# A change to a kernel

A Trainium2 kernel in raw Bass. Each change is traced through the code before it is run; then its result is given, and at the end why.

## The inputs

From the reference program:

~~~python
kernel_name = 'mk_perceiver_d1_seqx_r8_22f2fb'
~~~

The reference program's inputs, by name, type and shape:

~~~text
x: float32 [4, 128, 128]
ctx_1024: float32 [4, 2048, 128]
mask_Bx1xSxS2_if1: int32 [4, 1, 128, 2048]
L0_xattn_Wq: float32 [128, 128]
L0_xattn_bq: float32 [128]
L0_xattn_Wk: float32 [128, 128]
L0_xattn_bk: float32 [128]
L0_xattn_Wv: float32 [128, 128]
L0_xattn_bv: float32 [128]
L0_xattn_Wo: float32 [128, 128]
L0_xattn_bo: float32 [128]
L0_attn_wq: float32 [128, 128]
L0_attn_bq: float32 [128]
L0_attn_wk: float32 [128, 128]
L0_attn_bk: float32 [128]
L0_attn_wv: float32 [128, 128]
L0_attn_bv: float32 [128]
L0_ffn_W_exp: float32 [128, 512]
L0_ffn_b_exp: float32 [512]
L0_ffn_up_weights: float32 [9, 256, 2, 2]
L0_ffn_up_bias: float32 [512]
L0_ffn_down_weights: float32 [9, 256, 2, 2]
L0_ffn_W_con: float32 [512, 128]
L0_ffn_b_con: float32 [128]
L0_ffn_down_bias: float32 [128]
~~~

## The kernel

This version passes the check below. Parts that the changes do not touch are left out, as marked.

~~~python
from contextlib import ExitStack
import concourse.bass as bass
from concourse import mybir
F32 = mybir.dt.float32
BF16 = mybir.dt.bfloat16
I32 = mybir.dt.int32
ALU = mybir.AluOpType
ACT = mybir.ActivationFunctionType
AX = mybir.AxisListType
EPS = 1e-5
Q_PART = (0, 1, 2, 0, 1, 0)
K_PART = (0, 0, 0, 1, 1, 2)
SLOTS = len(Q_PART)
def perceiver_block(nc, x, ctx, mask, w_q, w_k, w_v, w_o, a_wqT, a_wkT, a_wvT, w_exp, b_exp, w_up,
                    up_bias, w_down, w_conT, bias_cols, bias_rows, out, q_scratch, q_full, row_scratch):
    B, S, D = x.shape
    KEYS = ctx.shape[1]
    H, DK = 16, 8
    KT = KEYS // 128
    PAIRS = H // 2
    G = B * PAIRS
    STEPS = KT // 2
    CHUNKS = KEYS // 512
# ... lines 24 to 26 left out
    ROWS = 16 * SLOTS
    MROWS = 3
    assert S == 128 and D == 128 and STEPS == 8 and CHUNKS == 4 and HB == 4
    with ExitStack() as es:
# ... lines 31 to 36 left out
        x_sb = sb("x_sb", [128, B, D])
# ... lines 38 to 50 left out
        identb = sb("identb", [128, 128], BF16)
# ... lines 52 to 62 left out
        kstack = sb("kstack", [128, 2, PAIRS, KEYS], BF16)
        qstack = sb("qstack", [128, B, PAIRS, 2 * S], BF16)
# ... lines 65 to 69 left out
        probs = sb("probs", [128, 4, 512])
        oT = sb("oT", [128, 2, S])
        osum = sb("osum", [128, 2, PAIRS, 2, DK + 1])
        rsum = sb("rsum", [128, 2, PAIRS, 2])
        att = sb("att", [128, D])
        attT = sb("attT", [128, S])
        x1 = sb("x1", [128, D])
        x1v = sb("x1v", [128, D])
        t_stats = sb("t_stats", [128, 6])
        t_mom = sb("t_mom", [128, 2])
# ... lines 80 to 93 left out
        f_h = probs
# ... lines 95 to 118 left out
        ps_a = psum("ps_a", [128, 2, 512])
        ps_b = psum("ps_b", [128, 3, 512])
        ps_o = psum("ps_o", [128, 2, 512])
        ps_m = psum("ps_m", [128, 512])
        in_x, in_x1, in_wq, in_wk, in_wv, in_rows, in_tail = map(sem, ("in_x", "in_x1", "in_wq", "in_wk", "in_wv", "in_rows", "in_tail"))
# ... lines 124 to 128 left out
        k_in = [sem(f"k_in{p}") for p in range(PAIRS)]
# ... lines 130 to 138 left out
        ctxT_ps, ctxT_ready, k_ps, k1_ready, k2_ready, k3_ready, v_ps, v_ready = map(
            sem, ("ctxT_ps", "ctxT_ready", "k_ps", "k1_ready", "k2_ready", "k3_ready", "v_ps", "v_ready"))
        a_ps, a_max, b_ps, p_ready, pv_done = map(sem, ("a_ps", "a_max", "b_ps", "p_ready", "pv_done"))
        negmax_ready, mparts_ready, m_ps, m_ready = map(sem, ("negmax_ready", "mparts_ready", "m_ps", "m_ready"))
        oT_ready, o_ps, osum_ready, att_ready, o_clear = map(sem, ("oT_ready", "o_ps", "osum_ready", "att_ready", "o_clear"))
        tail_ps, tail_sb, t_var, t_rs, t_xn_ready, s_max_ready, row_sums = map(
            sem, ("tail_ps", "tail_sb", "t_var", "t_rs", "t_xn_ready", "s_max_ready", "row_sums"))
        up_ready, up_b_ready, down_ready, up_ps, up_bps, up_bcol_ready, gelu_ready, dn_tps, w_dn_ready, dn_ps, y_ready = map(
            sem, ("up_ready", "up_b_ready", "down_ready", "up_ps", "up_bps", "up_bcol_ready", "gelu_ready",
                  "dn_tps", "w_dn_ready", "dn_ps", "y_ready"))
# ... lines 149 to 155 left out
        def chain_of(eng, s):
            n = [0]
            def link(ins, wait=True):
                n[0] += 1
                ins.then_inc(s, 1)
                if wait:
                    eng.wait_ge(s, n[0])
            return link
        LAG = 2
        AHEAD = 2
# ... lines 166 to 184 stand in the diff
            kind, b, what, c = task
            if kind == "flag":
                return low_read, 1
            if kind == "ffn":
                return (up_bcol_ready if what == "bias" else w_dn_ready), 1
            if kind == "prep":
                if what == "k" and b >= B:
# ... lines 192 to 214 stand in the diff
            if p < PAIRS - 2:
                return k_in[p], 16 * SLOTS * (b + 1)
            return (k_in[p], 16 * SLOTS * b) if b else (k_in_pool[p - PAIRS + 2], 16 * SLOTS)
        FFN_PHASES = ((0, B - 1), (B - 1, B))
        DOWN_BANK = (ps_o[:, 0, :], ps_o[:, 1, :], ps_a[:, 1, :], ps_m[:])
        def up_bank(j):
            return ps_b[:, j, :] if j < 3 else ps_a[:, 0, :]
        def g_bank(c):
            return ps_a[:, c, :] if c < 2 else ps_b[:, c - 2, :]
        def masked(eng):
            eng.wait_ge(flag_ready, 1)
            return eng.If(eng.value_load(flag[:], min_val=0, max_val=1) == 1)
        block = es.enter_context(nc.Block())
        @block.sync
        def _(sp):
# ... lines 230 to 242 stand in the diff
                sp.dma_start(kstack[ROWS:ROWS + MROWS, buf, :, :].bitcast(F32),
                             ones_rows[:].unsqueeze(1).broadcast_to([MROWS, PAIRS, KEYS // 2])).then_inc(ones_in, 16)
            def load_q(b):
                for s in range(SLOTS):
                    sp.dma_start(qstack[16 * s:16 * s + 16, b, :, :],
                                 q_scratch[:, Q_PART[s], b, :].rearrange("(p r) c -> r p c", r=16)).then_inc(q_in[b], 16)
            def load_k(b, p, slots=range(SLOTS)):
                for s in slots:
                    sp.dma_start(kstack[16 * s:16 * s + 16, b % 2, p, :],
                                 kparts[16 * p:16 * p + 16, K_PART[s], :]).then_inc(k_in[p], 16)
            def load_ctx(b, c):
                sp.wait_ge(ctxT_ps, CHUNKS * (b - 1) + c + 1)
                sp.dma_start(ctx_sb[:, 4 * c:4 * c + 4, :],
                             ctx[b % B, 512 * c:512 * c + 512, :].rearrange("(t k) d -> k t d", k=128)).then_inc(in_ctx[c], 16)
            sp.wait_ge(qpair_ready, 2)
            sp.dma_start(q_scratch[:, :, 0, :], qpair[:, :, 0, :, :].rearrange("p i h s -> p i (h s)")).then_inc(q_out0, 16)
            sp.wait_ge(q_out0, 16)
            load_q(0)
            sp.wait_ge(k1_ready, CHUNKS)
            load_k(0, 0, range(0, 3))
            sp.wait_ge(k2_ready, CHUNKS)
            load_k(0, 0, range(3, 5))
            sp.wait_ge(k3_ready, CHUNKS)
            load_k(0, 0, range(5, 6))
# ... lines 267 to 278 stand in the diff
            for dst, src in ((wo_sb, w_o), (aq_sb, a_wqT), (ak_sb, a_wkT), (av_sb, a_wvT)):
                sp.dma_start(dst[:], src).then_inc(in_tail, 16)
            for b in range(1, B):
                if b + 1 < B:
                    for c in range(CHUNKS):
                        load_ctx(b + 1, c)
                sp.wait_ge(k3_ready, CHUNKS * (b + 1))
                for p in range(PAIRS):
                    if b >= 2:
                        sp.wait_ge(b_ps, STEPS * ((b - 2) * PAIRS + p + 1))
                    load_k(b, p)
            def store(turn):
                for b in range(B):
                    sp.wait_ge(y_ready, B * turn + b + 1)
                    sp.dma_start(out[b], y_sb[:, b, :]).then_inc(y_out, 16)
                sp.wait_ge(y_out, 16 * B * (turn + 1))
            store(0)
            with masked(sp):
                sp.dma_start(g_q, q_full).then_inc(g_in_q, 16)
                for b in range(B):
                    for c in range(CHUNKS):
                        load_ctx(B + b, c)
                    if b >= 1:
                        sp.wait_ge(g_mask_read, b)
                    sp.dma_start(g_mask.bitcast(I32), mask[b, 0]).then_inc(g_in_mask, 16)
                store(1)
        @block.gpsimd
        def _(gp):
# ... lines 307 to 310 left out
            nc.gpsimd.tensor_copy(identb[:], ident[:]).then_inc(consts, 1)
# ... lines 312 to 381 left out
            PARTS += [("down", n) for n in range(STAGES, 2 * STAGES)]
            def power(i):
                gp.wait_ge(t_var, i + 1)
                nc.gpsimd.tensor_tensor(t_rstd[:], t_mom[:, 1:2], neg_half[:, 0:1], ALU.pow).then_inc(t_rs, 1)
            def load_k(p):
                for s in range(SLOTS):
                    gp.dma_start(kstack[16 * s:16 * s + 16, 0, p, :],
                                 kparts[16 * p:16 * p + 16, K_PART[s], :]).then_inc(k_in_pool[p - PAIRS + 2], 16)
# ... lines 390 to 392 left out
            load_k(PAIRS - 1)
            split_max(0)
            load_k(PAIRS - 2)
            part = 0
            for g in range(G):
                b, p = divmod(g, PAIRS)
                if g + 1 < G:
                    split_max(g + 1)
                if g == 0:
                    gp.dma_start(up_y[:, 0, :], w_exp).then_inc(in_ffn, 16)
                    gp.dma_start(down_y[:, STAGES % 2, :], w_conT).then_inc(in_ffn, 16)
                    gp.dma_start(block_y[:, 0, :], b_exp.rearrange("o (p c) -> (o p) c", p=BLOCKS)).then_inc(in_ffn, 16)
                    gp.dma_start(block_w[:], w_up[0:INNER, :].rearrange("s (p c) -> p s c", p=BLOCKS)).then_inc(in_ffn, 16)
# ... lines 406 to 419 stand in the diff
                for b in range(B, 2 * B):
                    power(2 * b)
                    power(2 * b + 1)
        @block.scalar
        def _(act_e):
            link = chain_of(act_e, act)
            def take(task, src):
                kind, b, what, c = task
                n = CHUNKS * b + c
                sl = slice(512 * c, 512 * c + 512)
                if what == "turn":
# ... lines 431 to 435 left out
                elif what == "v" and b >= B:
                    act_e.wait_ge(v_ps, n + 1)
                    nc.scalar.copy(g_v[:, sl], src).then_inc(v_ready, 1)
                elif kind in ("flag", "ffn"):
                    return
                elif what == "k":
# ... lines 442 to 444 left out
                    elif c == 0:
                        for p in range(PAIRS):
                            act_e.wait_ge(*k_loaded(b - 1, p))
                    nc.scalar.activation(kparts[:, 0, sl], src, ACT.Identity, bias=cols[:, 1:2]).then_inc(k1_ready, 1)
                elif what == "v":
                    act_e.wait_ge(v_ps, n + 1)
                    if b >= 2:
                        act_e.wait_ge(pv_done, STEPS * PAIRS * (b - 1))
                    nc.scalar.copy(vt[:, b % 2, 4 * c:4 * c + 4, :, 0:DK],
                                   src.rearrange("p (t h d) -> p t h d", t=4, h=H)).then_inc(v_ready, 1)
                else:
                    if what in ("project", "self_out"):
                        return
                    act_e.wait_ge(tail_ps, len(TAIL) * b + TAIL.index(what) + 1)
                    if what == "turn_att":
# ... lines 460 to 465 left out
                        nc.scalar.copy(s_v[:], src[:, 2 * S:2 * S + D]).then_inc(tail_sb, 1)
                    elif what == "scores":
                        act_e.wait_ge(s_max_ready, b + 1)
                        nc.scalar.activation(s_p[:], src[:, 0:S], ACT.Exp, bias=s_negmax[:],
                                             accum_out=s_sum[:]).then_inc(tail_sb, 1)
                    elif what == "turn_p":
                        nc.scalar.copy(s_pT[:], src[:, 0:S]).then_inc(tail_sb, 1)
                    elif what == "turn_x2":
                        nc.scalar.copy(f_xnT[:, S * (b % B):S * (b % B) + S], src[:, 0:S]).then_inc(tail_sb, 1)
            def exp_step(u):
# ... lines 476 to 482 stand in the diff
                    act_e.wait_ge(o_ps, g - 1)
                nc.scalar.copy(oT[:, g % 2, :], ps_o[:, g % 2, 0:S]).then_inc(oT_ready, 1)
            def place_max(g):
                act_e.wait_ge(m_ps, g + 1)
                nc.scalar.copy(qstack[ROWS:ROWS + MROWS, g // PAIRS, g % PAIRS, :],
                               ps_o[ROWS:ROWS + MROWS, g % 2, 256:384].bitcast(BF16)).then_inc(m_ready, 1)
            def load_mask(i):
                if i == 0:
                    act_e.wait_ge(q_out, 16)
                if i >= MRING:
                    act_e.wait_ge(mask_read, i - MRING + 1)
                act_e.dma_start(mask_sb[:, i % MRING, :], mask[i // CHUNKS, 0, :, 512 * (i % CHUNKS):512 * (i % CHUNKS) + 512]
                                ).then_inc(mask_in[i % MRING], 16)
            def take_xn(i):
                b0, b1 = PHASES[i]
                act_e.wait_ge(xnT_ps, i + 1)
# ... lines 499 to 508 stand in the diff
            link(nc.scalar.mul(abq_s[:], cols[:, 3:4], float(D) ** -0.5))
            for c in range(CHUNKS):
                take(("prep", 0, "v", c), V_BANK[c])
            place_max(0)
            for g in range(G):
                for k in range(STEPS):
                    exp_step(STEPS * g + k)
                    if k == 0 and 0 <= g - 4 < B * CHUNKS:
                        load_mask(g - 4)
                    if k == 2 and g >= 1:
                        take_outputs(g - 1)
                    if k == 6 and g + 1 < G:
# ... lines 521 to 527 stand in the diff
                    take(("tail", b, what, 0), ps_m[:])
            def hidden(turn, i):
                b0, b1 = FFN_PHASES[i]
                sl = slice(S * b0, S * b1)
                act_e.wait_ge(up_bcol_ready, 1)
                for j in range(HB):
                    act_e.wait_ge(up_ps, HB * (2 * turn + i) + j + 1)
                    nc.scalar.activation(f_h[:, j, sl], up_bank(j)[:, sl], ACT.Gelu,
                                         bias=up_bcol[:, j:j + 1]).then_inc(gelu_ready, 1)
            def last_tail(turn):
                for what in TAIL:
                    if what == "self_out":
                        hidden(turn, 0)
                    take(("tail", B * turn + B - 1, what, 0), ps_m[:])
                hidden(turn, 1)
            last_tail(0)
            with masked(act_e):
                act_e.wait_ge(y_out, 16 * B)
                for b in range(B):
                    for what, c in PREP:
                        take(("prep", B + b, what, c), ps_m[:])
                    with act_e.Fori(0, H) as h:
                        n = h + H * b + 1
                        act_e.wait_ge(g_max_ready, n)
                        nc.scalar.activation(g_s, g_s, ACT.Exp, bias=g_negmax, accum_out=g_sum).then_inc(g_p_ready, 1)
                        act_e.wait_ge(g_pT_ps, n)
                        for c in range(CHUNKS):
                            ins = nc.scalar.copy(g_pT[:, 512 * c:512 * c + 512], g_bank(c))
                        ins.then_inc(g_pT_ready, 1)
                    if b < B - 1:
                        tail(B + b)
                last_tail(1)
        @block.vector
        def _(ve):
            link = chain_of(ve, dve)
            def norm_stats(src, st, mom, done):
                link(nc.vector.bn_stats(st, src))
                link(nc.vector.bn_aggr(mom, st))
                nc.vector.tensor_scalar_add(mom[:, 1:2], mom[:, 1:2], EPS).then_inc(done, 1)
# ... lines 567 to 575 left out
            def chunk_max(ua):
                g, k = divmod(ua, STEPS)
                ve.wait_ge(a_ps, ua + 1)
                nc.vector.tensor_reduce(smax[:, g % 2, k // CHUNKS, k % CHUNKS:k % CHUNKS + 1], ps_a[:, ua % 2, :],
                                        AX.X, ALU.max).then_inc(a_max, 1)
            def row_max(g):
                ve.wait_ge(a_max, STEPS * (g + 1))
                if g >= 2:
                    ve.wait_ge(mparts_ready, g - 1)
                nc.vector.tensor_reduce(negmax[:, g % 2, :], smax[:, g % 2, :, :], AX.X, ALU.max,
                                        negate=True).then_inc(negmax_ready, 1)
            def sum_outputs(g):
                ve.wait_ge(o_ps, g + 1)
                src = ps_o[:, g % 2, 128:256].rearrange("q (e h r) -> q h r e", e=2, h=2)[:, :, 0:DK + 1, :]
                nc.vector.tensor_reduce(osum[:, (g // PAIRS) % 2, g % PAIRS, :, :], src, AX.X, ALU.add).then_inc(osum_ready, 1)
            def normalise(b):
                if b < B:
                    ve.wait_ge(osum_ready, PAIRS * (b + 1))
                if b >= 1:
                    ve.wait_ge(tail_ps, len(TAIL) * (b - 1) + 1)
                i = b % 2
                link(nc.vector.reciprocal(rsum[:, i, :, :], osum[:, i, :, :, DK]))
                nc.vector.tensor_tensor(att[:].rearrange("q (p h d) -> q p h d", p=PAIRS, h=2), osum[:, i, :, :, 0:DK],
                                        rsum[:, i, :, :].unsqueeze(3).broadcast_to([128, PAIRS, 2, DK]),
                                        ALU.mult).then_inc(att_ready, 1)
            def take(task, src):
                kind, b, what, c = task
                if what == "k" and b < B:
                    split_k(b, c, src)
                    return
                if kind == "flag":
                    ve.wait_ge(low_ps, 1)
                    nc.vector.tensor_reduce(flag_f[:], src[0:1, 0:128], AX.X, ALU.min).then_inc(low_read, 1)
                    ve.wait_ge(low_read, 1)
                    nc.vector.tensor_scalar(flag[:], flag_f[:], 0.0, None, ALU.is_equal).then_inc(flag_ready, 1)
                    return
                if kind == "ffn":
                    if what == "bias":
                        ve.wait_ge(up_bps, 1)
                        nc.vector.tensor_copy(up_bcol[:], src[:, 0:HB]).then_inc(up_bcol_ready, 1)
                    else:
                        ve.wait_ge(dn_tps, 1)
                        nc.vector.tensor_copy(xnT[:], src).then_inc(w_dn_ready, 1)
                    return
                if kind == "prep" or what not in ("project", "scores", "self_out"):
                    return
                ve.wait_ge(tail_ps, len(TAIL) * b + TAIL.index(what) + 1)
# ... lines 623 to 630 stand in the diff
                    link(nc.vector.reciprocal(s_rsum[:], s_sum[:]))
                    nc.vector.scalar_tensor_tensor(out=x2[:, b % B, :], in0=src[:, 0:D], scalar=s_rsum[:], in1=x1v[:],
                                                   op0=ALU.mult, op1=ALU.add).then_inc(tail_sb, 1)
                    ve.wait_ge(tail_sb, len(TAIL) * b + TAIL.index(what) + 1)
                    norm_stats(x2[:, b % B, :], t_stats[:], t_mom[:], t_var)
            def tail_norm(b, second):
                ve.wait_ge(t_rs, 2 * b + second + 1)
                nc.vector.tensor_scalar(t_xn[:], x2[:, b % B, :] if second else x1[:], t_mom[:, 0:1], t_rstd[:],
                                        ALU.subtract, ALU.mult).then_inc(t_xn_ready, 1)
            def search_mask(i):
# ... lines 641 to 643 left out
            def split_q(i):
# ... lines 645 to 647 left out
                link(nc.vector.tensor_scalar(qf[:, sl], ps_o[:, 0, sl], cols[:, 0:1], float(DK) ** -0.5, ALU.add, ALU.mult))
# ... lines 649 to 655 left out
            def norm_x(i):
                b0, b1 = PHASES[i]
                ve.wait_ge(rstd_ready, i + 1)
                for b in range(b0, b1):
                    nc.vector.tensor_scalar(xn[:, b, :], x_sb[:, b, :], moments[:, b, 0:1], rstd[:, b:b + 1],
                                            ALU.subtract, ALU.mult).then_inc(xn_ready, 1)
            def stats_x(i):
                b0, b1 = PHASES[i]
                ve.wait_ge((in_x, in_x1)[i], 16)
                for b in range(b0, b1):
                    link(nc.vector.bn_stats(stats[:, b, :], x_sb[:, b, :]), wait=(b == b1 - 1))
                for b in range(b0, b1):
                    link(nc.vector.bn_aggr(moments[:, b, :], stats[:, b, :]), wait=(b == b1 - 1))
                nc.vector.tensor_scalar_add(moments[:, b0:b1, 1], moments[:, b0:b1, 1], EPS).then_inc(var_ready, 1)
            stats_x(0)
            ve.wait_ge(consts, 1)
            link(nc.vector.tensor_reduce(parity[:], ident[:].rearrange("p (a j d) -> p j a d", j=2, d=DK), AX.XY, ALU.add),
                 wait=False)
            norm_x(0)
# ... lines 675 to 701 stand in the diff
                    if k == 0 and b > 0 and p == 1:
                        normalise(b - 1)
                    if k == 3 and 0 <= g - 5 < B * CHUNKS:
                        search_mask(g - 5)
# ... lines 706 to 718 stand in the diff
            def tail(b):
                for what in TAIL:
                    if what in ("turn_x1", "turn_x2"):
                        tail_norm(b, what == "turn_x2")
                    take(("tail", b, what, 0), ps_m[:])
            def result(turn):
                if turn == 0:
                    ve.wait_ge(down_ready, 1)
                link(nc.vector.tensor_tensor(x2b[:], x2[:], out_bias[:].unsqueeze(1).broadcast_to([128, B, D]), ALU.add))
                for b in range(B):
                    ve.wait_ge(dn_ps, B * turn + b + 1)
                    nc.vector.tensor_tensor(y_sb[:, b, :], DOWN_BANK[b][:, 0:D], x2b[:, b, :], ALU.add).then_inc(y_ready, 1)
            tail(B - 1)
            result(0)
            with masked(ve):
# ... lines 734 to 736 left out
                for b in range(B):
# ... lines 738 to 742 left out
                    with ve.Fori(0, H) as h:
# ... lines 744 to 757 left out
                        nc.vector.tensor_copy(sums[:, bass.ds(h, 1), 0:DK], ps_m[:, 0:DK].unsqueeze(1)).then_inc(g_o_read, 1)
# ... lines 759 to 761 left out
                    tail(B + b)
                result(1)
        @block.tensor
        def _(pe):
            def put(task, dst):
                kind, b, what, c = task
                n = CHUNKS * b + c
                if kind == "flag":
                    pe.wait_ge(low_ready, 1)
                    nc.tensor.transpose(dst[0:1, 0:128], mask_low[:], ident[:]).then_inc(low_ps, 1)
                elif what == "bias":
                    pe.wait_ge(up_b_ready, 1)
                    for j in range(HB):
                        ins = nc.tensor.matmul(dst[:, j:j + 1], up_b[:, 128 * j:128 * j + 128], ident[0:1, 0:1],
                                               start=True, stop=True)
                    ins.then_inc(up_bps, 1)
                elif what == "down":
                    pe.wait_ge(down_ready, 1)
                    for j in range(HB):
                        ins = nc.tensor.transpose(dst[:, 128 * j:128 * j + 128], down_y[:, 0, 128 * j:128 * j + 128], ident[:])
                    ins.then_inc(dn_tps, 1)
                elif what == "turn":
                    pe.wait_ge(in_ctx[c], 16 * (b + 1))
                    for t in range(4):
                        ins = nc.tensor.transpose(dst[:, 128 * t:128 * t + 128], ctx_sb[:, 4 * c + t, :], ident[:])
                    ins.then_inc(ctxT_ps, 1)
                elif what == "k":
                    pe.wait_ge(ctxT_ready, n + 1)
                    pe.wait_ge(in_wk, 32)
                    nc.tensor.matmul(dst, wk_sb[:], ctxT[:, 512 * c:512 * c + 512], start=True, stop=True).then_inc(k_ps, 1)
                elif what == "v":
                    pe.wait_ge(ctxT_ready, n + 1)
                    pe.wait_ge(in_wv, 16)
                    for t in range(4):
                        key = 512 * c + 128 * t
                        ins = nc.tensor.matmul(dst[:, 128 * t:128 * t + 128], ctxT[:, key:key + 128], wv_sb[:],
                                               start=True, stop=True)
                    ins.then_inc(v_ps, 1)
                elif what == "turn_att":
                    pe.wait_ge(att_ready, b + 1)
                    nc.tensor.transpose(dst[:, 0:S], att[:], ident[:]).then_inc(tail_ps, 1)
                elif what == "project":
                    pe.wait_ge(in_tail, 64)
                    nc.tensor.matmul(dst[:, 0:D], attT[:], wo_sb[:], start=True, stop=True).then_inc(tail_ps, 1)
                elif what in ("turn_x1", "turn_x2"):
                    pe.wait_ge(t_xn_ready, 2 * b + 1 + (what == "turn_x2"))
                    nc.tensor.transpose(dst[:, 0:S], t_xn[:], ident[:]).then_inc(tail_ps, 1)
                elif what == "qkv":
                    nc.tensor.matmul(dst[:, 0:S], aq_sb[:], t_xnT[:], start=True, stop=True)
                    nc.tensor.matmul(dst[:, S:2 * S], ak_sb[:], t_xnT[:], start=True, stop=True)
                    nc.tensor.matmul(dst[:, 2 * S:2 * S + D], t_xnT[:], av_sb[:], start=True, stop=True).then_inc(tail_ps, 1)
                elif what == "scores":
                    nc.tensor.matmul(dst[:, 0:S], s_qT[:], s_kT[:], start=True, stop=True).then_inc(tail_ps, 1)
                elif what == "turn_p":
                    nc.tensor.transpose(dst[:, 0:S], s_p[:], ident[:]).then_inc(tail_ps, 1)
                elif what == "self_out":
                    nc.tensor.matmul(dst[:, 0:D], s_pT[:], s_v[:], start=True, stop=True).then_inc(tail_ps, 1)
            def put_misc(task):
# ... lines 820 to 826 stand in the diff
                if k == 0:
                    pe.wait_ge(*k_loaded(b, p))
                    pe.wait_ge(q_in[b], 16 * SLOTS)
                if ua >= 2:
                    pe.wait_ge(a_max, ua - 1)
                h, c = divmod(k, CHUNKS)
                nc.tensor.matmul(ps_a[:, ua % 2, :], qstack[0:ROWS, b, p, S * h:S * h + S],
                                 kstack[0:ROWS, b % 2, p, 512 * c:512 * c + 512], start=True, stop=True).then_inc(a_ps, 1)
            def scores_by_key(u):
                g, k = divmod(u, STEPS)
                b, p = divmod(g, PAIRS)
                if k == 0:
# ... lines 839 to 849 stand in the diff
            def outputs(u):
                g, k = divmod(u, STEPS)
                b, p = divmod(g, PAIRS)
                pe.wait_ge(p_ready, u + 1)
                if k == 0:
                    if p == 0:
                        pe.wait_ge(v_ready, CHUNKS * (b + 1))
                    if g == 0:
                        pe.wait_ge(o_clear, 2)
                    if g >= 2:
                        pe.wait_ge(osum_ready, g - 1)
                for e in range(2):
                    for h in range(2):
                        j = 2 * e + h
                        ins = nc.tensor.matmul(ps_o[32 * j:32 * j + DK + 1, g % 2, 0:S],
                                               vt[:, b % 2, 2 * k + e, 2 * p + h, :],
                                               probs[:, u % 4, 128 * j:128 * j + 128],
                                               start=(k == 0), stop=(k == STEPS - 1))
                ins.then_inc(pv_done, 1)
            def turn_outputs(g):
                pe.wait_ge(oT_ready, g + 1)
                if g + 2 < G:
                    pe.wait_ge(m_ready, g + 3)
                nc.tensor.transpose(ps_o[:, g % 2, 128:256], oT[:, g % 2, :], ident[:]).then_inc(o_ps, 1)
            def turn_max(g):
# ... lines 875 to 877 left out
                for h in range(2):
                    ins = nc.tensor.transpose(ps_o[ROWS:ROWS + MROWS, g % 2, 256 + 64 * h:320 + 64 * h].bitcast(BF16),
                                              mparts[:, g % 2, h, :], identb[:])
                ins.then_inc(m_ps, 1)
            def turn_xn(i):
                for b in range(*PHASES[i]):
                    pe.wait_ge(xn_ready, b + 1)
                    ins = nc.tensor.transpose(ps_m[:, S * b:S * b + S], xn[:, b, :], ident[:])
                ins.then_inc(xnT_ps, 1)
            def project_q(i):
# ... lines 888 to 904 stand in the diff
            put(("prep", 0, "turn", 3), ps_b[:, 0, :])
            put(("prep", 0, "k", 2), K_BANK[2])
            turn_xn(1)
            put(("prep", 0, "k", 3), K_BANK[3])
            project_q(1)
            for c in range(CHUNKS):
                if c == 1:
                    pe.wait_ge(ctxT_ready, CHUNKS)
                if c == 3:
# ... lines 914 to 931 stand in the diff
                        turn_max(g + 1)
                    if k == 7 and g >= 1:
                        turn_outputs(g - 1)
                    if misc_task(g, k):
# ... lines 936 to 942 stand in the diff
            def up(turn, i, j):
# ... lines 944 to 950 stand in the diff
                i = int(b == B - 1)
                pe.wait_ge(w_dn_ready, 1)
                pe.wait_ge(gelu_ready, HB * (2 * turn + i + 1))
                if (turn, b) == (0, 0):
                    pe.wait_ge(osum_ready, G)
                for j in range(HB):
                    ins = nc.tensor.matmul(DOWN_BANK[b][:, 0:D], f_h[:, j, S * b:S * b + S], w_dn[:, j, :],
                                           start=(j == 0), stop=(j == HB - 1))
# ... lines 959 to 972 stand in the diff
                for b in range(B):
                    for what, c in PREP:
                        put_misc(("prep", B + b, what, c))
                    pe.wait_ge(g_k_ready, CHUNKS * (b + 1))
                    pe.wait_ge(v_ready, CHUNKS * (B + b + 1))
                    with pe.Fori(0, H) as h:
                        n = h + H * b + 1
                        pe.wait_ge(g_qh_ready, n)
                        for c in range(CHUNKS):
                            ins = nc.tensor.matmul(g_bank(c), g_qh, g_kT[:, 512 * c:512 * c + 512], start=True, stop=True)
                        ins.then_inc(g_s_ps, 1)
                        pe.wait_ge(g_p_ready, n)
                        for t in range(KT):
                            ins = nc.tensor.transpose(g_bank(t // 4)[:, 128 * (t % 4):128 * (t % 4) + 128],
                                                      g_s[:, 128 * t:128 * t + 128], ident[:])
                        ins.then_inc(g_pT_ps, 1)
                        pe.wait_ge(g_pT_ready, n)
                        for t in range(KT):
                            ins = nc.tensor.matmul(ps_m[:, 0:DK], g_pT[:, 128 * t:128 * t + 128],
                                                   g_v[:, bass.ds(h * DK + D * t, DK)], start=(t == 0), stop=(t == KT - 1))
                        ins.then_inc(g_o_ps, 1)
                    pe.wait_ge(g_o_read, 2 * H * (b + 1))
                    if b < B - 1:
                        tail(B + b)
# ... lines 997 to 1030 left out
~~~

## The check

Each version is built for the chip and then run in the instruction-level simulator with its race detector on. The run must end, and the outputs must be finite and agree with the reference within bounds. A version can fail by a data race, a semaphore race, a deadlock, NaN or inf, wrong values, a read of memory that it has not written, or a refusal by the build. The simulator fills memory that was never written with NaN and refuses most reads of bytes that still belong to an earlier tile.

## Change 1, to the kernel above

~~~diff
--- before.py
+++ after.py
@@ -166,19 +166,26 @@
         PREP = [(what, c) for c in range(CHUNKS) for what in ("turn", "k")] + [("v", c) for c in range(CHUNKS)]
         PREP_AT = {0: ("turn", 0), 2: ("turn", 1), 4: ("v", 0), 6: ("v", 1), 8: ("turn", 2), 14: ("turn", 3),
                    48: ("v", 2), 50: ("v", 3), 22: ("k", 0), 26: ("k", 1), 30: ("k", 2), 34: ("k", 3)}
+        PREP_FIRST = {8: ("turn", 0), 10: ("turn", 1), 12: ("v", 0), 14: ("v", 1), 16: ("turn", 2), 18: ("turn", 3),
+                      22: ("k", 0), 26: ("k", 1), 30: ("k", 2), 34: ("k", 3), 48: ("v", 2), 50: ("v", 3)}
         TAIL = ["turn_att", "project", "turn_x1", "qkv", "scores", "turn_p", "self_out", "turn_x2"]
         TAIL_AT = dict(zip((10, 12, 20, 38, 41, 44, 46, 54), TAIL))
         FFN_AT = {48: ("flag", 0, "low", 0), 50: ("ffn", 0, "bias", 0), 52: ("ffn", 0, "down", 0)}
         def misc_task(g, k):
             b, p = divmod(g, PAIRS)
             at = STEPS * p + k
-            if b + 1 < B and at in PREP_AT:
-                return ("prep", b + 1) + PREP_AT[at]
+            prep_at = PREP_AT if b else PREP_FIRST
+            if b + 1 < B and at in prep_at:
+                return ("prep", b + 1) + prep_at[at]
             if b > 0 and at in TAIL_AT:
                 return "tail", b - 1, TAIL_AT[at], 0
             if b == B - 1:
                 return FFN_AT.get(at)
             return None
+        def ahead(g, k):
+            if g == 0:
+                return [(AHEAD - 1) * STEPS + 2 * k, (AHEAD - 1) * STEPS + 2 * k + 1]
+            return [STEPS * (g + AHEAD) + k] if g + AHEAD < G else []
         def at(g, k, step):
             return STEPS * (g % PAIRS) + k == step
         def read_of(task):
@@ -192,23 +199,25 @@
                     return g_k_ready, CHUNKS * (b - B) + c + 1
                 return {"turn": ctxT_ready, "k": k2_ready, "v": v_ready}[what], CHUNKS * b + c + 1
             return tail_sb, len(TAIL) * b + TAIL.index(what) + 1
-        before = {}
-        last = (v_ready, CHUNKS)
+        MISC = (ps_m[:], ps_b[:, 2, :])
+        bank, before = {}, {}
+        last = [(v_ready, CHUNKS), (v_ready, CHUNKS)]
         for g_ in range(G):
             for k_ in range(STEPS):
-                if misc_task(g_, k_):
-                    before[misc_task(g_, k_)] = last
-                    last = read_of(misc_task(g_, k_))
-        for what_ in TAIL:
-            before["tail", B - 1, what_, 0] = last
-            last = read_of(("tail", B - 1, what_, 0))
-        last = (y_ready, B)
-        for b_ in range(B, 2 * B):
-            for t_ in [("prep", b_) + t for t in PREP] + [("tail", b_, what_, 0) for what_ in TAIL]:
-                before[t_] = last
-                last = read_of(t_)
+                t_ = misc_task(g_, k_)
+                if t_:
+                    bank[t_] = len(bank) % 2
+                    before[t_] = last[bank[t_]]
+                    last[bank[t_]] = read_of(t_)
+        second_free = last[1]
+        for t_ in ([("tail", B - 1, what_, 0) for what_ in TAIL]
+                   + [t_ for b_ in range(B, 2 * B) for t_ in [("prep", b_) + prep_ for prep_ in PREP]
+                      + [("tail", b_, what_, 0) for what_ in TAIL]]):
+            bank[t_] = 0
+            before[t_] = last[0] if t_[:3] != ("prep", B, PREP[0][0]) or t_[3] != PREP[0][1] else (y_ready, B)
+            last[0] = read_of(t_)
         PHASES = ((0, 1), (1, B))
-        WARM = 16
+        WARM, KEEP = 16, 8
         K_BANK = (ps_a[:, 0, :], ps_a[:, 1, :], ps_o[:, 1, :], ps_b[:, 1, :])
         V_BANK = (ps_m[:], ps_b[:, 0, :], ps_b[:, 2, :], ps_m[:])
         def k_loaded(b, p):
@@ -230,13 +239,12 @@
             sp.dma_start(x_sb[:, 0, :], x[0]).then_inc(in_x, 16)
             sp.dma_start(ctx_sb[:, 0:4, :], ctx[0, 0:512, :].rearrange("(t k) d -> k t d", k=128)).then_inc(in_ctx[0], 16)
             sp.dma_start(wq_sb[:], w_q).then_inc(in_wq, 16)
+            sp.dma_start(x_sb[:, 1:B, :], x[1:B].rearrange("b s d -> s b d")).then_inc(in_x1, 16)
             sp.dma_start(wk_sb[:], w_k).then_inc(in_wk, 16)
             sp.dma_start(cols[:], bias_cols).then_inc(in_wk, 16)
             for c in range(1, CHUNKS):
                 sp.dma_start(ctx_sb[:, 4 * c:4 * c + 4, :],
                              ctx[0, 512 * c:512 * c + 512, :].rearrange("(t k) d -> k t d", k=128)).then_inc(in_ctx[c], 16)
-                if c == 1:
-                    sp.dma_start(x_sb[:, 1:B, :], x[1:B].rearrange("b s d -> s b d")).then_inc(in_x1, 16)
             sp.dma_start(wv_sb[:], w_v).then_inc(in_wv, 16)
             sp.wait_ge(consts, 3)
             for buf in range(2):
@@ -267,12 +275,13 @@
             load_k(0, 1)
             for c in range(CHUNKS):
                 load_ctx(1, c)
-            for p in range(2, PAIRS - 2):
-                load_k(0, p)
+            load_k(0, 2)
             sp.dma_start(rows[:].rearrange("p r d -> p (r d)"), bias_rows.partition_broadcast(128)).then_inc(in_rows, 16)
             sp.wait_ge(qpair_ready, 4)
             sp.dma_start(q_scratch[:, :, 1:B, :], qpair[:, :, 1:B, :, :].rearrange("p i b h s -> p i b (h s)")).then_inc(q_out, 16)
             sp.dma_start(q_full, qf[:]).then_inc(q_saved, 16)
+            for p in range(3, PAIRS - 2):
+                load_k(0, p)
             sp.wait_ge(q_out, 16)
             for b in range(1, B):
                 load_q(b)
@@ -406,14 +415,16 @@
                     gp.dma_start(ub_row[:], up_bias).then_inc(in_ffn, 16)
                     load_stage(0)
                     load_stage(1)
-                if b > 0 and p in (2, 6):
-                    power(2 * (b - 1) + (p == 6))
+                if b > 0 and p == 6:
+                    power(2 * (b - 1) + 1)
                 if b + 1 < B and p in (3, 4):
                     split_third(b + 1, 2 * (p - 3))
                     split_third(b + 1, 2 * (p - 3) + 1)
                 elif g >= 1 and part < len(PARTS):
                     stage_part(PARTS[part])
                     part += 1
+                if b > 0 and p == 1:
+                    power(2 * (b - 1))
             power(2 * (B - 1))
             power(2 * (B - 1) + 1)
             with masked(gp):
@@ -476,7 +487,7 @@
                 act_e.wait_ge(b_ps, u + 1)
                 if u >= 4:
                     act_e.wait_ge(pv_done, u - 3)
-                nc.scalar.activation(probs[:, u % 4, :], ps_b[:, u % 3, :], ACT.Exp).then_inc(p_ready, 1)
+                nc.scalar.activation(probs[:, u % 4, :], ps_b[:, u % 2, :], ACT.Exp).then_inc(p_ready, 1)
             def take_outputs(g):
                 act_e.wait_ge(pv_done, STEPS * (g + 1))
                 if g >= 2:
@@ -499,10 +510,9 @@
                 nc.scalar.copy(xnT[:, S * b0:S * b1], ps_m[:, S * b0:S * b1]).then_inc(xnT_ready, 1)
             take(("prep", 0, "turn", 0), ps_b[:, 0, :])
             take_xn(0)
-            take(("prep", 0, "turn", 1), ps_b[:, 1, :])
             for c in range(CHUNKS):
-                if c + 2 < CHUNKS:
-                    take(("prep", 0, "turn", c + 2), ps_b[:, (c + 2) % 3, :])
+                if c + 1 < CHUNKS:
+                    take(("prep", 0, "turn", c + 1), ps_b[:, (c + 1) % 3, :])
                 take(("prep", 0, "k", c), K_BANK[c])
                 if c == 2:
                     take_xn(1)
@@ -521,7 +531,7 @@
                         place_max(g + 1)
                     g_, k_ = divmod(STEPS * g + k - 1, STEPS)
                     if g_ >= 0 and misc_task(g_, k_):
-                        take(misc_task(g_, k_), ps_m[:])
+                        take(misc_task(g_, k_), MISC[bank[misc_task(g_, k_)]])
             take_outputs(G - 1)
             def tail(b):
                 for what in TAIL:
@@ -623,8 +633,8 @@
                 if what == "project":
                     nc.vector.tensor_tensor(x1[:], src[:, 0:D], xo_sb[:, b % B, :], ALU.add).then_inc(tail_sb, 1)
                     ve.wait_ge(tail_sb, len(TAIL) * b + TAIL.index(what) + 1)
+                    norm_stats(x1[:], t_stats[:], t_mom[:], t_var)
                     link(nc.vector.tensor_tensor(x1v[:], x1[:], rows[:, 1, :], ALU.add), wait=False)
-                    norm_stats(x1[:], t_stats[:], t_mom[:], t_var)
                 elif what == "scores":
                     nc.vector.tensor_reduce(s_negmax[:], src[:, 0:S], AX.X, ALU.max, negate=True).then_inc(s_max_ready, 1)
                 elif what == "self_out":
@@ -675,27 +685,25 @@
             stats_x(1)
             ve.wait_ge(in_wk, 32)
             split_q(0)
+            norm_x(1)
             for c in range(CHUNKS):
                 split_k(0, c, K_BANK[c])
-                if c == 0:
-                    norm_x(1)
             split_q(1)
             for i in range(2):
                 nc.vector.memset(ps_o[:, i, 0:S], 0.0).then_inc(o_clear, 1)
-            for ua in range(AHEAD * STEPS):
+            for ua in range((AHEAD - 1) * STEPS):
                 chunk_max(ua)
-                if ua == STEPS - 1:
-                    row_max(0)
+            row_max(0)
             for g in range(G):
                 b, p = divmod(g, PAIRS)
                 for k in range(STEPS):
-                    if g + AHEAD < G:
-                        chunk_max(STEPS * (g + AHEAD) + k)
-                    if k == 0 and g + 1 < G:
+                    for ua in ahead(g, k):
+                        chunk_max(ua)
+                    if k == (3 if g == 0 else 0) and g + 1 < G:
                         row_max(g + 1)
                     if k == 0 and g >= 2:
                         sum_outputs(g - 2)
-                    if (g, k) == (1, 2):
+                    if (g, k) == (6, 2):
                         ve.wait_ge(in_rows, 16)
                         link(nc.vector.tensor_tensor(xo_sb[:], x_sb[:], rows[:, 0:1, :].broadcast_to([128, B, D]), ALU.add),
                              wait=False)
@@ -706,13 +714,13 @@
                     if b == B - 1 and at(g, k, 46):
                         ve.wait_ge(mask_read, B * CHUNKS)
                         nc.vector.tensor_reduce(mask_low[:], mask_min[:], AX.X, ALU.min).then_inc(low_ready, 1)
-                    if b > 0 and (at(g, k, 19) or at(g, k, 51)):
+                    if b > 0 and (at(g, k, 18) or at(g, k, 51)):
                         tail_norm(b - 1, at(g, k, 51))
                     for late in (1, 2):
                         g_, k_ = divmod(STEPS * g + k - late, STEPS)
                         task = misc_task(g_, k_) if g_ >= 0 else None
                         if task and (task[2] == "k") == (late == 2):
-                            take(task, ps_m[:])
+                            take(task, MISC[bank[task]])
             sum_outputs(G - 2)
             sum_outputs(G - 1)
             normalise(B - 1)
@@ -820,7 +828,7 @@
                 pe.wait_ge(*before[task])
                 if task[0] == "tail" and task[2] != TAIL[0]:
                     pe.wait_ge(tail_sb, len(TAIL) * task[1] + TAIL.index(task[2]))
-                put(task, ps_m[:])
+                put(task, MISC[bank[task]])
             def scores_by_query(ua):
                 g, k = divmod(ua, STEPS)
                 b, p = divmod(g, PAIRS)
@@ -839,11 +847,11 @@
                     pe.wait_ge(m_ready, g + 1)
                     if g == 0:
                         pe.wait_ge(ones_in, 16 * 2)
-                if u >= 3:
-                    pe.wait_ge(p_ready, u - 2)
+                if u >= 2:
+                    pe.wait_ge(p_ready, u - 1)
                 for e in range(2):
                     key = 128 * (2 * k + e)
-                    ins = nc.tensor.matmul(ps_b[:, u % 3, 256 * e:256 * e + 256],
+                    ins = nc.tensor.matmul(ps_b[:, u % 2, 256 * e:256 * e + 256],
                                            kstack[0:ROWS + MROWS, b % 2, p, key:key + 128],
                                            qstack[0:ROWS + MROWS, b, p, :], start=True, stop=True)
                 ins.then_inc(b_ps, 1)
@@ -888,17 +896,18 @@
                 sl = slice(S * PHASES[i][0], S * PHASES[i][1])
                 pe.wait_ge(xnT_ready, i + 1)
                 nc.tensor.matmul(ps_o[:, 0, sl], wq_sb[:], xnT[:, sl], start=True, stop=True).then_inc(q_ps, 1)
-            def keep_clock():
-                for i in range(WARM):
-                    nc.tensor.transpose(ps_a[:, 0, 0:64].bitcast(BF16), identb[:], identb[:])
+            def keep_clock(n, dst=ps_b[:, 0, 0:64]):
+                for i in range(n):
+                    nc.tensor.transpose(dst.bitcast(BF16), identb[:], identb[:])
             pe.wait_ge(consts, 1)
-            keep_clock()
+            keep_clock(WARM)
             put(("prep", 0, "turn", 0), ps_b[:, 0, :])
             turn_xn(0)
-            put(("prep", 0, "turn", 1), ps_b[:, 1, :])
+            keep_clock(KEEP, ps_a[:, 1, 0:64])
             pe.wait_ge(in_wq, 16)
             project_q(0)
             put(("prep", 0, "k", 0), K_BANK[0])
+            put(("prep", 0, "turn", 1), ps_b[:, 1, :])
             put(("prep", 0, "turn", 2), ps_b[:, 2, :])
             put(("prep", 0, "k", 1), K_BANK[1])
             pe.wait_ge(ctxT_ready, 1)
@@ -914,18 +923,20 @@
                     pe.wait_ge(v_ready, 1)
                 put(("prep", 0, "v", c), V_BANK[c])
             pe.wait_ge(k2_ready, CHUNKS)
-            keep_clock()
-            for ua in range(AHEAD * STEPS):
+            pe.wait_ge(v_ready, CHUNKS)
+            keep_clock(2 * WARM)
+            for ua in range((AHEAD - 1) * STEPS):
                 scores_by_query(ua)
+                keep_clock(WARM // 3)
+            keep_clock(2 * WARM)
             pe.wait_ge(o_clear, 2)
-            pe.wait_ge(v_ready, CHUNKS)
             turn_max(0)
             for g in range(G):
                 for k in range(STEPS):
                     u = STEPS * g + k
                     scores_by_key(u)
-                    if g + AHEAD < G:
-                        scores_by_query(STEPS * (g + AHEAD) + k)
+                    for ua in ahead(g, k):
+                        scores_by_query(ua)
                     if u >= LAG:
                         outputs(u - LAG)
                     if k == 5 and g + 1 < G:
@@ -936,7 +947,10 @@
                         put_misc(misc_task(g, k))
             for u in range(STEPS * G - LAG, STEPS * G):
                 outputs(u)
+            pe.wait_ge(a_max, STEPS * G)
+            keep_clock(KEEP, ps_a[:, 1, 0:64])
             turn_outputs(G - 1)
+            keep_clock(KEEP, ps_a[:, 1, 0:64])
             def tail(b):
                 for what in TAIL:
                     put_misc(("tail", b, what, 0))
@@ -944,7 +958,7 @@
                 b0, b1 = FFN_PHASES[i]
                 pe.wait_ge(tail_sb, len(TAIL) * (B * turn + b1))
                 if (turn, i) == (0, 0):
-                    pe.wait_ge(*((p_ready, STEPS * G) if j < 3 else (a_max, STEPS * G)))
+                    pe.wait_ge(*((p_ready, STEPS * G), (p_ready, STEPS * G), second_free, (a_max, STEPS * G))[j])
                 nc.tensor.matmul(up_bank(j)[:, S * b0:S * b1], up_y[:, STAGES % 2, 128 * j:128 * j + 128],
                                  f_xnT[:, S * b0:S * b1], start=True, stop=True).then_inc(up_ps, 1)
             def down(turn, b):
@@ -959,14 +973,14 @@
                 ins.then_inc(dn_ps, 1)
             def last_tail(turn):
                 for what in TAIL:
-                    if what == "turn_x2":
-                        down(turn, 0)
                     put_misc(("tail", B * turn + B - 1, what, 0))
+                    if turn == 0 and what not in ("turn_att", "project"):
+                        keep_clock(KEEP, ps_a[:, 1, 0:64])
                     for j in {"turn_att": (0,), "project": (1, 2, 3)}.get(what, ()):
                         up(turn, 0, j)
                 for j in range(HB):
                     up(turn, 1, j)
-                for b in range(1, B):
+                for b in range(B):
                     down(turn, b)
             last_tail(0)
             with masked(pe):
~~~

### Trace

1. Hunks in order.
- PREP_FIRST gives batch 0 its own prep slots. `ahead` makes g=0 issue two query chunks per step.
- `MISC = (ps_m, ps_b[:,2,:])`, with `bank`, a per-bank `before`, and `second_free`.
- Sync: x[1:B] loads earlier; load_k(0,3..5) comes after the q stores.
- gpsimd: the first `power` moves to the end of p=1.
- Exp and scores_by_key use ps_b bank u%2.
- ACT prologue takes turn 1 inside the loop. `take` uses MISC.
- VE: x1v after norm_stats; norm_x(1) before split_k; fewer prologue chunks; row_max(1) at k=3; xo_sb at (6,2); tail_norm at 18.
- PE: reordered prologue, extra keep_clock, the v_ready wait moved up, `up` waits, and all `down` calls at the end.

2. Sizes: DOWN_BANK has four entries and ps_o[:,0] holds S*B columns, so B=4, PAIRS=8, G=32, STEPS=8 is taken.

3. `ahead`: the prologue runs ua 0..7. g=0 gives 8+2k and 9+2k, so 8..23. g=1 gives 24..31; g=29 gives 248..255; later g give none. Each ua runs once, in order, on both PE and VE. Each PE write from ua=2 on waits `a_max, ua - 1`, so bank ua%2 was read.

4. Is smax overwritten early? Group 2 reuses slot 0 from ua=16, at g=0 k=4; row_max(0) ran before the loop. Group 3 reuses slot 1 at g=1 k=0; row_max(1) ran at g=0 k=3, just after chunks 14 and 15. At g=1 k=0, row_max(2) needs a_max 24, already issued.

5. Does row_max(1) at k=3 stall PE? turn_max(1) comes at PE k=5 and needs split_max(1), the first act of gpsimd's g=0 iteration. PE chunks 14 and 15 are issued at k=3, before turn_max(1). No cycle.

6. K loads: PE needs pair 2 at g=0 k=4; `load_k(0, 2)` stands before the qpair_ready wait. Pair 3 is needed at g=1 k=0. Its load follows `qpair_ready, 4`, tied to split_q(1), which VE runs before its main loop. q_in[1] is first needed at g=6. Closed.

7. ps_b with two banks: scores_by_key(u) waits `p_ready, u - 1`, meaning exp(u-2) finished reading bank u%2. For u=0,1 the earlier readers of banks 0 and 1 were v chunk 1 and k chunk 3; PE now waits v_ready 4 and k2_ready 4. Probs keep their u%4 ring and pv_done wait.

8. MISC: `bank[t_] = len(bank) % 2` evaluates the length before the insertion, so indices alternate from 0. Batch 0 has 12 tasks, batches 1 and 2 have 20 each, batch 3 has 8+3: 63 in all. Both banks start behind v_ready 4, which covers V_BANK[2]=ps_b[:,2,:] and V_BANK[3]=ps_m. Middle trip: k chunk 0 at step 22 has index 6, bank 0, and waits for turn 2's ctxT_ready; k chunk 2 at step 30 waits k2_ready 5. PE, ACT and VE all take the bank from the same dictionary.

9. Are two open tasks dangerous in SBUF? Each tail put after the first still waits `tail_sb` of its predecessor, so the tail chain is serial. A v or k put waits its own ctxT_ready. In PREP_FIRST, v0 at 12 follows turn 0 at 8, and v1 at 14 follows turn 1 at 10. The k bank waits only k2_ready though ACT also reads it; split_k's body is left out, but that release test is the same as on the single bank before.

10. Last tasks: index 61 is ("ffn","down") at step 52, bank 1; index 62 is turn_x2 at 54, bank 0. So second_free is w_dn_ready 1, and up_bank(2) waits it. All tail tasks of batch 3 are set to bank 0, matching ACT and VE passing `ps_m[:]`. The turn-1 head gets (y_ready, B), as before.

11. PE prologue: k0 to ps_a 0, turn1 to ps_b 1, turn2 to ps_b 2, k1 to ps_a 1, turn3 to ps_b 0, k2 to ps_o 1, k3 to ps_b 1. ACT takes turn1, k0, turn2, k1, turn3, k2, xn(1), k3. PE k1 waits ctxT_ready 2, which ACT gives without needing k1. k3 overwrites ps_b 1 after ctxT_ready 4. No cycle among the printed waits.

12. VE norm_x(1) now precedes split_k(0,0). It needs rstd_ready 2, fed by var_ready from stats_x(1), earlier on VE. If gpsimd did a key third before that power, it would block; gpsimd's prologue lines are left out, so this stays a risk. project_q(1) into ps_o 0 waits xnT_ready 2, downstream of norm_x(1), which VE runs after split_q(0) read that bank. The new order is safe there.

13. keep_clock: the default ps_b[:,0,0:64] is used before turn 0 and, later, after v_ready 4; both precede scores_by_key(0). The ps_a[:,1,0:64] uses come before k1 and after `a_max, STEPS * G`. 64 fp32 words viewed as BF16 give 128 columns for a bf16 identity transpose, the form used before. No engine reads that bank again until down(0,2), whose `start` overwrites.

14. gpsimd power at p=1: split_max(g+1) precedes it, so turn_max at k=5 is fed. It waits t_var from project, put at step 12 and read on VE at 13. VE's tail_norm at 18 waits t_rs. turn_x1 is put at 20. power(odd) stays at p=6, keeping count order.

15. x1v is linked without a wait after norm_stats. Does self_out read it stale? Its `link(reciprocal(s_rsum))` waits the running count, which includes x1v. xo_sb at (6,2) is likewise covered by normalise(0)'s link at g=9, before project at step 12.

16. Removing down(0) from before turn_x2 drops a gelu wait ahead of up(turn,1,j), which writes the banks hidden(turn,0) reads. The Trainium skill's PSUM page makes a same-bank TensorE write against a ScalarE read a collision. But up with i=1 waits tail_sb 8*(B*turn+B), raised by ACT's turn_x2 copy, which ACT issues after hidden(turn,0). The skill gives ScalarE a strict FIFO queue, and the increment fires on the completion of that later copy. Closed for both turns.

17. down(0,0) still waits osum_ready G first, before ps_o is written; down(3) into ps_m waits gelu 8, after ACT's turn_x2 read. f_h columns written by hidden(1) are 384:512, disjoint from those down(0..2) read.

18. Forecast: no fault follows from the printed lines. The riskiest new access is up(turn,1) into banks under gelu, closed by the turn_x2 tail_sb wait; what remains is the unseen gpsimd prologue order in step 12.

Verdict before the run: it passes the check (chance of passing: 86 in 100).

### Result

The version passed the check.

## Why change 1 passed

A near version failed with a data race:

~~~text
PsumBankConflict: PSUM bank conflict (core 0): PE WRITE(ps_o) and the earlier DVE READ(ps_o) both use PSUM bank 5, partitions 0-31, and nothing orders them: the earlier instruction is DVE instruction #449 and engine PE is only synchronized with DVE instructions through #448.
Prior Instruction I-3332 : DVE TensorReduce wait:S[o_ps]>=31 out=[dt.float32@osum_set+252:[[288, 128], [1, 18]]] in=[dt.float32@ps_o_set+128:[[1024, 128], [32, 2], [1, 9], [64, 2]]] op=AluOpType.add axis=AxisListType.X  update:S[osum_ready]++1
[cut]
~~~

From that version to this one:

~~~diff
--- before.py
+++ after.py
@@ -948,7 +948,8 @@
             for u in range(STEPS * G - LAG, STEPS * G):
                 outputs(u)
-            keep_clock(KEEP, ps_o[:, 0, 384:448])
+            pe.wait_ge(a_max, STEPS * G)
+            keep_clock(KEEP, ps_a[:, 1, 0:64])
             turn_outputs(G - 1)
-            keep_clock(KEEP, ps_o[:, 0, 384:448])
+            keep_clock(KEEP, ps_a[:, 1, 0:64])
             def tail(b):
                 for what in TAIL:
@@ -975,5 +976,5 @@
                     put_misc(("tail", B * turn + B - 1, what, 0))
                     if turn == 0 and what not in ("turn_att", "project"):
-                        keep_clock(KEEP, ps_o[:, 0, 384:448])
+                        keep_clock(KEEP, ps_a[:, 1, 0:64])
                     for j in {"turn_att": (0,), "project": (1, 2, 3)}.get(what, ()):
                         up(turn, 0, j)
~~~

The riskiest spot is the clock-keeping after the last `outputs`. Those transposes carry no data but still write PSUM, so their bank must have no reader in flight.

Here they write `ps_a[:, 1, 0:64]`. That bank's last DVE reader before them is chunk 255 (255 % 2 = 1), in `chunk_max`, which raises `a_max` to 256. `pe.wait_ge(a_max, STEPS * G)` waits for exactly 8 × 32 = 256.

The near version wrote `ps_o[:, 0, 384:448]` without a wait. Its message names a DVE read with `S[o_ps]>=31`, input offset 128 and output offset 252 = 144 + 6 × 18. That is `sum_outputs(30)`, run after the loop on bank 5, which is `ps_o[:, 0, :]`. PE's last wait on that chain was `osum_ready` 30, in `outputs` for group 31, so it covered groups only through 29. The message does not name the PE instruction; likely it is the first `keep_clock`, before `turn_outputs(G - 1)`.

Columns 384:448 and 128:256 are disjoint. The deciding rule, from the message and the Trainium skill's PSUM page, counts bank and quadrant. In the passing version PE next writes bank 5 in `down(0, 0)`, after `osum_ready` 32.

The trace in hindsight. The forecast was right. Step 13 decided it: it places the late `ps_a[:,1,0:64]` writes "after `a_max, STEPS * G`". It did not spell out that chunk 255 is the last reader of that bank; the count confirms it. Step 17 closes the other half, since `down(0,0)` waits `osum_ready` 32 before writing `ps_o`. 

Steps 9 and 12 rested on left-out lines: whether `k2_ready` also covers ACT's read of the key bank, and the gpsimd prologue order before `rstd_ready` 2. The pass settles both for the simulator only. On the chip, not run.

To carry over. When dummy PE transposes are added to keep the clock up, find the last ScalarE or VectorE access to the whole target bank, whatever its columns, and the PE wait that covers it. A wait two groups back on a two-bank ring covers the bank that this group writes, but not the latest reader of the other bank.
